# A change to a kernel

A Trainium2 kernel in raw Bass. Each change is traced through the code before it is run; then its result is given, and at the end why.

## The inputs

From the reference program:

~~~python
kernel_name = 'mk_adaln_d1_jaxref_r4_08ee38'
~~~

The reference program's inputs, by name, type and shape:

~~~text
L0_attn_x: float32 [4, 1024, 256]
L0_attn_wq: float32 [256, 256]
L0_attn_bq: float32 [256]
L0_attn_wk: float32 [256, 256]
L0_attn_bk: float32 [256]
L0_attn_wv: float32 [256, 256]
L0_attn_bv: float32 [256]
L0_attn_wg: float32 [256, 256]
L0_attn_bg: float32 [256]
L0_attn_wo: float32 [256, 256]
L0_attn_bo: float32 [256]
L0_attn_wd: float32 [16, 256]
L0_attn_bd: float32 [16]
L0_attn_gamma: float32 [256]
L0_attn_beta: float32 [256]
L0_ffn_norm_weight: float32 [256]
L0_ffn_router_w: float32 [8, 256]
L0_ffn_sw1: float32 [256, 1024]
L0_ffn_sb1: float32 [1024]
L0_ffn_sw2: float32 [1024, 256]
L0_ffn_sb2: float32 [256]
L0_ffn_ew1: float32 [8, 256, 1024]
L0_ffn_eb1: float32 [8, 1024]
L0_ffn_ew2: float32 [8, 1024, 256]
L0_ffn_eb2: float32 [8, 256]
L0_c: float32 [4, 256]
L0_wmod: float32 [256, 1536]
~~~

## The kernel

This version passes the check below. Parts that the changes do not touch are left out, as marked.

~~~python
from contextlib import ExitStack
import numpy as np
import concourse.bass as bass
from concourse import mybir
F32 = mybir.dt.float32
BF16 = mybir.dt.bfloat16
I32 = mybir.dt.int32
U32 = mybir.dt.uint32
ALU = mybir.AluOpType
ACT = mybir.ActivationFunctionType
AX = mybir.AxisListType
P = 128
B, T, E = 4, 1024, 256
H = 16
HD = E // H
NT = B * T // P
TB = T // P
KC = E // P
NE = 8
HID = 1024
HC = HID // P
# ... lines 22 to 39 left out
OPEN = 1
SLOTS = 2 * B * T + NE * P
NTILE = SLOTS // P
def constants():
# ... lines 44 to 51 left out
    ident = np.eye(P, dtype=f)
    relu = np.maximum(np.arange(P)[:, None] - np.arange(P)[None, :], 0).astype(f)
    before = (np.arange(P)[:, None] < np.arange(P)[None, :]).astype(f)
    same_head = (np.arange(P)[:, None] // HD == np.arange(P)[None, :] // HD).astype(f) / f(HD)
    hi, lo = (k // 8 * 8).astype(f), (k % 8).astype(f)
    one = np.ones(T, f)
    kext = (np.stack([one] + [hi] * 3 + [lo] * 3 + [one] * 3).view(np.uint32) >> 16).astype(np.uint16)
# ... lines 59 to 67 stand in the diff
    def __init__(self, eng, sem, alone=None):
        self.eng, self.sem, self.n, self.base, self.alone = eng, sem, 0, 0, alone
    def start(self, base):
        self.base, self.n = base, 0
# ... lines 72 to 75 left out
    def apart(self, ins):
        self.n += 1
        ins.then_inc(self.sem, 1)
        self.eng.wait_ge(self.sem, self.alone(self.eng, self.base + self.n))
def build(nc, a, out, dbg=None, upto=99):
    ctx = ExitStack()
    with ctx:
        def sb(name, shape, dt=F32):
            return ctx.enter_context(nc.sbuf_tensor(name, shape, dt))
        def sem(name):
            return ctx.enter_context(nc.semaphore(name))
        def dram(name, shape, dt=F32):
            return nc.dram_tensor(name, shape, dt).ap() if not dbg else nc.dram_tensor(name, shape, dt, kind="ExternalOutput").ap()
        qkS = dram("qkS", [B, 2, 3, E, T], BF16)
        qeS = dram("qeS", [B, H, N_EXT, T], BF16)
        vS = dram("vS", [B, P, TB, H * 32])
        gS = dram("gS", [B, E, T])
        oS = dram("oS", [B, E, T])
        ldS = dram("ldS", [B, H])
# ... lines 95 to 102 stand in the diff
        hib = [t[:, :] for t in bank]
        max_ps = hib[0:2]
        out_ps = hib[2:4]
        X = sb("X", [P, NT, E])
        W = sb("W", [P, NE, 2, 2048])
        ident = sb("ident", [P, P])
        ones = sb("ones", [P, P])
        relu_t = sb("relu_t", [P, P])
        head_avg = sb("head_avg", [P, P])
        wT = sb("wT", [P, 5, KC, E])
        rows = sb("rows", [P, 4, B, E])
# ... lines 114 to 124 left out
        def region(e, k, n, dt=F32):
            ap = W[:, :, :, :].rearrange("p e w x -> p (e w x)")[:, e * 4096 + k:e * 4096 + k + n]
            return ap if dt == F32 else ap.bitcast(dt)
# ... lines 128 to 158 left out
        misc = sb("misc", [P, 4, E])
        qrow = misc[0:H, :, :].rearrange("p k e -> p (k e)")
# ... lines 161 to 198 left out
        PR, MK, OH1, OH2, P2, MM, TOT, EXC, POS = (route(i) for i in range(9))
# ... lines 200 to 205 left out
        ntf = region(4, 2816, NE)
        nti = region(4, 2824, NE, I32)
        tinc = region(4, 2832, NE)
        tslot = region(4, 2840, NE)
        etf = region(4, 2848, 80)
# ... lines 211 to 228 stand in the diff
        Yt = [wT[:, 4, i, :] for i in range(2)]
# ... lines 230 to 237 stand in the diff
        s_wtr = sem("weights_transposed")
        s_wev = sem("weights_copied")
        s_ce = sem("c_exp")
        s_sc = sem("c_silu")
# ... lines 242 to 255 left out
        s_vev = sem("v_copied")
        s_gate = sem("gate_made")
        s_cosm = sem("rope_cos_part")
        s_rr = sem("roped")
# ... lines 260 to 262 left out
        s_p3 = sem("part3")
# ... lines 264 to 266 left out
        s_mean = sem("h_mean")
        s_z16 = sem("decay_logit")
        s_zb = sem("decay_z")
# ... lines 270 to 281 left out
        s_mc = sem("max_combined")
# ... lines 283 to 299 left out
        s_gt = sem("gated")
# ... lines 301 to 305 left out
        s_nst = sem("n_stored")
        s_ntr = sem("n_transposed")
        s_nT = sem("n_copied")
# ... lines 309 to 312 left out
        s_g2 = sem("shared_down")
        s_g2m = sem("shared_scaled")
        s_g2e = sem("shared_added")
        s_c3 = sem("front_a_chain")
        s_c3b = sem("front_b_chain")
# ... lines 318 to 336 stand in the diff
        s_xtr = sem("x_tile_transposed")
        s_xT = sem("x_tile_copied")
        s_u2 = sem("expert_up_half")
        s_hn = sem("hidden_copied")
        s_htr = sem("hidden_transposed")
        s_hr = sem("hidden_relu")
# ... lines 343 to 354 stand in the diff
            if not isinstance(count, int):
                if eng not in count_reg:
                    count_reg[eng] = eng.alloc_register(f"count{len(count_reg)}")
                eng.reg_add(count_reg[eng], count, 0)
                count = count_reg[eng]
            eng.wait_ge(s_ones, 1)
            return count
# ... lines 362 to 364 left out
        def _(sp):
            for opened in (s_ldo, s_pout, s_gout, s_vout, s_qeo, s_od[0], s_od[1], s_mrow):
                sp.nop().then_inc(opened, OPEN)
            def cst(dst, src):
                sp.dma_start(dst, src).then_inc(s_cst, 16)
# ... lines 370 to 397 left out
            with sp.Fori(0, B) as b:
                for c in range(4):
                    w, oc = c // 2, c % 2
                    sp.wait_ge(s_p3, OPEN + 4 * b + c + 1)
                    sp.dma_start(qkS[bass.ds(b, 1), w, :, P * oc:P * oc + P, :].rearrange("o k p t -> p (o k) t"),
                                 pb[:, c, :, :]).then_inc(s_pout, 16)
                sp.wait_ge(s_gate, OPEN + 4 * b + 4)
# ... lines 405 to 407 left out
                sp.wait_ge(s_vev, OPEN + 4 * b + 4)
# ... lines 409 to 413 left out
                for r0, r1, src in ((0, 3, 0), (3, 6, 0), (6, 9, 3)):
                    sp.dma_start(qeS[bass.ds(b, 1), :, r0:r1, :].rearrange("o h r t -> h (o r) t"),
                                 qeb[:, src:src + 3, :]).then_inc(s_qeo, 16)
            sp.wait_ge(s_ldo, OPEN + 16 * B)
            sp.dma_start(LDb[:, :], ldS.rearrange("b h -> (b h)").unsqueeze(0).broadcast_to([P, B * H])).then_inc(s_ldb, 16)
# ... lines 419 to 422 left out
            for i in range(4):
                for h in range(GH):
                    sp.dma_start(stackK[i][ROW_M:ROWS_FAR, h, :], a["c_kext"].bitcast(BF16)).then_inc(s_kx, 16)
            def load_stack(b, hg):
                for j in range(6):
                    for w, part, st in ((0, Q_PART[j], stackQ[hg]), (1, K_PART[j], stackK[hg])):
                        src = qkS[bass.ds(b, 1), w, part, 64 * hg:64 * hg + 64, :].rearrange("o (h d) t -> d (o h) t", d=HD)
# ... lines 430 to 472 left out
            def store_inverses(b0, b1, count):
                sp.dma_start(rS[b0:b1, :, :].rearrange("b h (q x) -> (h q) b x", x=P), sums[:, b0:b1, :]).then_inc(s_ro, 16)
                sp.wait_ge(s_ro, count)
            def load3(b):
                sp.dma_start(OT, oS[bass.ds(b, 1), :, :].rearrange("o (c p) t -> p (o c) t", p=P)).then_inc(s_ot, 16)
                for h in range(H):
                    sp.dma_start(RB[HD * (h % 8):HD * (h % 8) + HD, h // 8, :],
                                 rS[bass.ds(b, 1), h, :].broadcast_to([HD, T])).then_inc(s_rb, 16)
                sp.dma_start(GT, gS[bass.ds(b, 1), :, :].rearrange("o (c p) t -> p (o c) t", p=P)).then_inc(s_ot, 16)
            def guarded(b, last):
                for hg in range(HG):
# ... lines 484 to 489 left out
                    if last and hg == 3:
# ... lines 491 to 495 left out
                        sp.dma_start(sb2_row, a["L0_ffn_sb2"].unsqueeze(0).broadcast_to([P, E])).then_inc(s_sw, 16)
                        sp.dma_start(nw_row, a["L0_ffn_norm_weight"].unsqueeze(0).broadcast_to([P, E])).then_inc(s_sw, 16)
# ... lines 498 to 501 left out
            def body3(b, last):
# ... lines 503 to 506 left out
                sp.dma_start(nS[bass.ds(b * T, T), :].rearrange("(t p) e -> p t e", p=P), H2).then_inc(s_nst, 16)
# ... lines 508 to 511 left out
            sp.wait_ge(s_inv, 2)
            store_inverses(B - 1, B, 32)
            with sp.Fori(1, B - 1) as b:
                body3(b, False)
# ... lines 516 to 533 stand in the diff
                         a["L0_ffn_eb2"].rearrange("e o -> (e o)").unsqueeze(0).broadcast_to([P, NE * E])).then_inc(s_eb2, 16)
            sp.wait_ge(s_tix, 1)
            sp.wait_ge(s_nst, 16 * B)
            load_expert(4)
            load_expert(5)
# ... lines 539 to 552 stand in the diff
            g = nc.gpsimd
            for opened in (s_cosm, s_dec, s_qe):
                pool.nop().then_inc(opened, OPEN)
            chain = Chain(pool, s_pool, apart)
            g.memset(ones[:, :], 1.0).then_inc(s_ones, 1)
            pool.wait_ge(s_cst, 16 * build.n_cst)
            POOL_CH = 8
            with pool.Fori(0, B) as b:
                chain.start(b * POOL_CH)
                for c in range(4):
                    pool.wait_ge(s_qkev, 8 * b + 2 * c + 2)
                    if c:
                        pool.wait_ge(s_rr, OPEN + 4 * b + c)
# ... lines 566 to 572 left out
                pool.wait_ge(s_qeo, apart(pool, OPEN + 48 * b))
# ... lines 574 to 580 left out
                g.nop().then_inc(s_qe, 1)
# ... lines 582 to 596 left out
            def pool3(b):
                chain.start(POOL3 + 2 * b)
                bb = bass.ds(b, 1)
                if not isinstance(b, int):
                    pool.wait_ge(s_g2e, apart(pool, OPEN + 4 * b - 4))
                chain.apart(g.tensor_tensor(gabo, rows[:, 0, bb, :].rearrange("p o e -> p (o e)"), bo_row[:, :], ALU.mult))
                xb = X[:, bass.ds(b * TB, TB), :]
                g.tensor_tensor(xb, xb, gabo.unsqueeze(1).broadcast_to([P, TB, E]), ALU.add).then_inc(s_xbo, 1)
                pool.wait_ge(s_h2, b + 1)
                chain.apart(g.tensor_tensor(gbsb, rows[:, 3, bb, :].rearrange("p o e -> p (o e)"), sb2_row, ALU.mult))
                g.tensor_tensor(xb, xb, gbsb.unsqueeze(1).broadcast_to([P, TB, E]), ALU.add).then_inc(s_xsb, 1)
            POOL3 = B * POOL_CH
            pool.wait_ge(s_sw, 64)
# ... lines 610 to 653 stand in the diff
            for opened in (s_relu, s_hT):
                act.nop().then_inc(opened, OPEN)
            act.wait_ge(s_wev, 6)
            s.activation(cE, smallT[:, 48:56].rearrange("p (c b) -> p c b", c=KC), ACT.Exp, scale=-1.0).then_inc(s_ce, 1)
            act.wait_ge(s_var, 1)
            s.activation(tmpB[:, :], tmpA[:, :], ACT.Sqrt).then_inc(s_sq, 1)
            with act.Fori(0, B) as b:
                for half in range(2):
                    for fc in range(KC):
                        n = 2 * half + fc
                        act.wait_ge(s_tr, apart(act, OPEN + 4 * b + n + 1))
                        if n == 0:
                            act.wait_ge(s_proj, OPEN + 17 * b)
                            act.wait_ge(s_mean, apart(act, OPEN + b))
# ... lines 668 to 671 left out
                def part1(c):
                    act.wait_ge(s_rr, OPEN + 4 * b + c + 1)
                    if c == 0:
                        act.wait_ge(s_pout, OPEN + 64 * b)
                    s.copy(pb[:, c, 0, :], rope_r[:, c % 2, :]).then_inc(s_p1, 1)
                def part2(c):
                    act.wait_ge(s_r1, 4 * b + c + 1)
                    s.copy(pb[:, c, 1, :], rope_r[:, c % 2, :]).then_inc(s_p2, 1)
                for j in range(8):
# ... lines 681 to 683 left out
                    if j == 0:
                        act.wait_ge(s_rr, OPEN + 4 * b)
                        act.wait_ge(s_cosm, OPEN + 4 * b)
                    s.activation(qs[:, c, 512 * half:512 * half + 512], hib[j % 4], ACT.Identity,
                                 bias=fcol[:, 2 * w + oc:2 * w + oc + 1], scale=0.25 if w == 0 else 1.0).then_inc(s_qkev, 1)
# ... lines 689 to 693 left out
                for j in range(8, 12):
                    act.wait_ge(s_proj, OPEN + 17 * b + j + 1)
                    if j == 8:
                        act.wait_ge(s_gate, OPEN + 4 * b)
                    oc, half = (j - 8) // 2, j % 2
                    s.activation(ge[:, j - 8, :], hib[j % 4], ACT.Exp, bias=fcol[:, 6 + oc:7 + oc], scale=-1.0).then_inc(s_gexp, 1)
# ... lines 700 to 704 left out
                act.wait_ge(s_zb, OPEN + b + 1)
                s.activation(lt[:, 1:2], lt[:, 0:1], ACT.Exp, scale=-1.0).then_inc(s_e16, 1)
                act.wait_ge(s_pd, b + 1)
                s.activation(lt[:, 3:4], lt[:, 2:3], ACT.Exp, scale=-8.0 * LN2).then_inc(s_e16, 1)
# ... lines 709 to 713 left out
            def out_copy(gr, qh):
                act.wait_ge(s_pv, BLOCKS * gr + 8 * qh + 8 + 4)
                act.wait_ge(s_od[qh], OPEN + 128 * gr)
                s.copy(Os[qh], out_ps[qh]).then_inc(s_oev, 1)
            def act_slot(b, hg):
                gr = base_of(b) + hg
                for i in range(GH):
                    hcol = b * H + (GH * hg + i)
                    s.activation(Dec[hg % 2][:, i, :], relu_t[:, :], ACT.Exp, scale=LDb[:, bass.ds(hcol, 1)]).then_inc(s_dect, 1)
# ... lines 723 to 729 left out
            act.nop().then_inc(s_exp, 2)
            act.nop().then_inc(s_oev, 2)
            with act.Fori(0, B) as b:
                for hg in range(HG):
                    if hg < 2:
                        act.wait_ge(s_dec, apart(act, OPEN + 16 * base_of(b)))
                    else:
                        act.wait_ge(s_dec, apart(act, OPEN + 16 * (base_of(b) + hg - 1)))
                    act_slot(b, hg)
            def act_shared(b):
                for half in range(2):
                    for hc in range(HC):
                        n = HC * half + hc
                        act.wait_ge(s_g1, 16 * b + n + 1)
                        if hc == 0:
                            act.wait_ge(s_g2, OPEN + 4 * b + 2 * half)
                        s.activation(HT[:, hc, :], hib[n % 2], ACT.Relu, bias=sb1c[:, hc:hc + 1]).then_inc(s_relu, 1)
            def act3b(b):
                for n in range(4):
                    act.wait_ge(s_ntr, 4 * b + n + 1)
                    half, fc = n // 2, n % 2
                    s.copy(NTr[:, fc, 512 * half:512 * half + 512], low[n]).then_inc(s_nT, 1)
# ... lines 752 to 757 left out
            s.activation(PR.rearrange("p t e -> p (t e)"), LG[:, :, :].rearrange("p t e -> p (t e)"), ACT.Exp, scale=-1.0).then_inc(s_ex4, 1)
            act_shared(B - 1)
            def x_copy(i, it, u):
                act.wait_ge(s_xtr, OPEN + i + 1)
                if not (isinstance(i, int) and i < 2):
                    act.wait_ge(s_u2, 2 * i - 2)
                s.copy(XT[u % 2].rearrange("p c t -> p (c t)"), hib[2 + u % 2][:, 0:KC * P]).then_inc(s_xT, 1)
            def relu(i, u, e):
                act.wait_ge(s_htr, apart(act, i + 1))
                if not (isinstance(i, int) and i < 2):
                    act.wait_ge(s_d, apart(act, i - 1))
                for hc in range(HC):
                    s.activation(Ht[u % 2][:, hc, :], low[2 + hc // 4][:, P * (hc % 4):P * (hc % 4) + P], ACT.Relu,
                                 bias=smallT[:, bass.ds(e * HC + 56 + hc, 1)]).then_inc(s_hr, 1)
            def act5(it, first, last):
                for u in range(4):
                    i = 4 * it + u
                    e = act.value_load(ET[0:1, bass.ds(i, 1)], min_val=0, max_val=NE - 1)
                    if not last or u + 2 < 4:
                        x_copy(i + 2, it, u + 2)
                    relu(i, u, e)
            act.wait_ge(s_pos, 1)
            x_copy(0, 0, 0)
            x_copy(1, 0, 1)
            act5(0, True, False)
# ... lines 783 to 792 stand in the diff
            for i in range(5):
                dve.wait_ge(s_wtr, i + 1)
                v.tensor_copy(wT[:, i, :, :].rearrange("p c e -> p (c e)"), (low + hib)[i]).then_inc(s_wev, 1)
            dve.wait_ge(s_wtr, 6)
            v.tensor_copy(smallT[:, :], hib[1][:, 0:56 + NE * HC]).then_inc(s_wev, 1)
# ... lines 798 to 804 left out
            for c in range(KC):
                for b in range(B):
                    v.tensor_scalar(scB[:, c, b, :], ones[:, :], scT[:, c, b:b + 1], None, ALU.mult).then_inc(s_sc, 1)
# ... lines 808 to 811 left out
            for n in range(8):
                b, half = n // 2, n % 2
                dve.wait_ge(s_mod, n + 2)
                v.tensor_copy(rows[:, 2 * half:2 * half + 2, b, :], low[n % 4].rearrange("p (k e) -> p k e", k=2)).then_inc(s_modc, 1)
# ... lines 816 to 843 left out
            def batch(b, per):
                chain.start(base1 + b * per)
                for t in range(TB):
                    tt = b * TB + t
# ... lines 848 to 854 left out
                v.tensor_scalar(mean2[:, :], mean2[:, :], 1.0 / T, None, ALU.mult).then_inc(s_mean, 1)
                def rest2(c):
                    dve.wait_ge(s_p2, 4 * b + c + 1)
                    v.tensor_tensor(pb[:, c, 2, :], rope_r[:, c % 2, :], pb[:, c, 1, :], ALU.subtract).then_inc(s_p3, 1)
                for c in range(4):
                    dve.wait_ge(s_qkev, apart(dve, 8 * b + 2 * c + 2))
# ... lines 861 to 985 left out
            def tail(b):
# ... lines 987 to 989 left out
                for n in range(4):
# ... lines 991 to 995 left out
                    xx = X[:, bass.ds(b * TB + 2 * n, 2), :]
# ... lines 997 to 1008 left out
                dve.wait_ge(s_nst, 16 * b)
                dve.wait_ge(s_ntr, 4 * b)
# ... lines 1011 to 1034 left out
            def dve_shared(b, n0, n1):
                dve.wait_ge(s_xsb, b + 1)
                for n in range(n0, n1):
                    dve.wait_ge(s_g2, OPEN + 4 * b + n + 1)
                    u = U[:, n % 2, :].rearrange("p (t e) -> p t e", t=2)
                    v.tensor_tensor(u, hib[2 + n % 2].rearrange("p (t e) -> p t e", t=2),
                                    rows[:, 3, bass.ds(b, 1), :].broadcast_to([P, 2, E]), ALU.mult).then_inc(s_g2m, 1)
                    dve.wait_ge(s_g2m, OPEN + 4 * b + n + 1)
                    xx = X[:, bass.ds(b * TB + 2 * n, 2), :]
                    v.tensor_tensor(xx, xx, u, ALU.add).then_inc(s_g2e, 1)
            def dve3b(b):
                dve.wait_ge(s_lg, b + 1)
                v.tensor_copy(LG[:, bass.ds(b * TB, TB), :].rearrange("p t e -> p (t e)"), hib[3][:, 0:TB * NE]).then_inc(s_lgc, 1)
# ... lines 1048 to 1058 left out
            with dve.Fori(1, B - 1) as b:
                tail(b)
                dve_shared(b - 1, 0, 2)
                front_a(b + 1)
                dve_shared(b - 1, 2, 4)
                front_b(b + 1)
                dve3b(b)
            tail(B - 1)
# ... lines 1067 to 1073 stand in the diff
            c5(v.reciprocal(PR.rearrange(flat), PR.rearrange(flat)))
            src = PR
            for k, OH in ((0, OH1), (1, OH2)):
                m, ix = m12[:, k, :], i12[:, k, :]
                c5(v.tensor_reduce(m, src, AX.X, ALU.max))
                c5(v.tensor_tensor(MK, src, m.unsqueeze(2).broadcast_to([P, NT, NE]), ALU.is_equal))
                c5(v.tensor_tensor(MK, MK, eidx, ALU.mult))
                c5(v.tensor_reduce(ix, MK, AX.X, ALU.min))
                c5(v.tensor_tensor(OH, eidx, ix.unsqueeze(2).broadcast_to([P, NT, NE]), ALU.is_equal))
                if k == 0:
                    c5(v.scalar_tensor_tensor(P2.rearrange(flat), OH.rearrange(flat), -2.0, PR.rearrange(flat), ALU.mult, ALU.add))
                    src = P2
            v.tensor_tensor(MM.rearrange(flat), OH1.rearrange(flat), OH2.rearrange(flat), ALU.add).then_inc(s_m4, 1)
# ... lines 1087 to 1092 left out
            dve.wait_ge(s_pe4, 1)
# ... lines 1094 to 1099 left out
            c5(v.tensor_copy(ntf, nti))
            c5(v.tensor_tensor_scan(tinc, one32[:, 0:NE], ntf, 0.0, ALU.mult, ALU.add))
            c5(v.tensor_tensor(tslot, tinc, ntf, ALU.subtract))
            c5(v.tensor_scalar(tslot, tslot, float(P), None, ALU.mult))
            c5(v.tensor_tensor(EXC, EXC, tslot.unsqueeze(1).broadcast_to([P, NT, NE]), ALU.add))
            c5(v.tensor_tensor(POS.rearrange(flat), low[0][:, 0:NT * NE], EXC.rearrange(flat), ALU.add))
            for k, OH in ((0, OH1), (1, OH2)):
# ... lines 1107 to 1121 stand in the diff
                    if half == 0 and not (isinstance(i, int) and i < 2):
                        dve.wait_ge(s_htr, i - 1)
                    v.tensor_copy(Hn[u % 2][:, 512 * half:512 * half + 512], low[half]).then_inc(s_hn, 1)
            def result(i, it, u, e):
# ... lines 1126 to 1132 stand in the diff
                for u in range(4):
                    i = 4 * it + u
                    e = dve.value_load(ET[0:1, bass.ds(i, 1)], min_val=0, max_val=NE - 1)
                    if not last or u + 1 < 4:
                        hidden(i + 1, u + 1)
                    result(i, it, u, e)
            dve.wait_ge(s_pos, 1)
            dve.wait_ge(s_eb2, 16)
            hidden(0, 0)
            dve5(0, False)
# ... lines 1143 to 1162 stand in the diff
            for opened in (s_g2, s_xtr, s_tr, s_proj):
                pe.nop().then_inc(opened, OPEN)
            pe.wait_ge(s_cst, 16 * build.n_cst)
            banks = low + hib
# ... lines 1167 to 1190 left out
            def project(b, j):
                dst = hib[j % 4]
# ... lines 1193 to 1196 left out
                elif j < 16:
                    for k in range(2):
                        tt = 2 * (j - 12) + k
# ... lines 1200 to 1205 left out
            with pe.Fori(0, B) as b:
                for half in range(2):
                    for fc in range(KC):
                        n = 2 * half + fc
                        for k in range(4):
                            tt = 4 * half + k
                            pe.wait_ge(s_xh, TB * b + tt + 1)
# ... lines 1213 to 1216 left out
                for j in range(17):
                    if j == 0:
                        pe.wait_ge(s_hT, OPEN + 4 * b + 4)
                        pe.wait_ge(s_vev, OPEN + 4 * b)
                        pe.wait_ge(s_zb, OPEN + b)
# ... lines 1222 to 1225 left out
                    elif j == 16:
                        pe.wait_ge(s_vev, OPEN + 4 * b + 1)
                        pe.wait_ge(s_mean, OPEN + b + 1)
                    project(b, j)
            pe.wait_ge(s_hT, OPEN + 4 * B)
            pe.wait_ge(s_vev, OPEN + 4 * B)
            pe.wait_ge(s_zb, OPEN + B)
# ... lines 1233 to 1309 left out
            def pe3(b):
                pe.wait_ge(s_gt, b + 1)
                for n in range(4):
                    if n == 0:
                        pe.wait_ge(s_nT, 4 * b)
                    for k in range(2):
                        tt = 2 * n + k
# ... lines 1317 to 1323 stand in the diff
                    for hc in range(HC):
                        n = HC * half + hc
                        if n >= 2:
                            pe.wait_ge(s_relu, OPEN + 16 * b + n - 1)
                        else:
                            pe.wait_ge(s_relu, OPEN + 16 * b)
# ... lines 1330 to 1335 stand in the diff
                        if n == 0:
                            pe.wait_ge(s_g2m, OPEN + 4 * b)
                            pe.wait_ge(s_lgc, b + 1)
                        elif n >= 2:
                            pe.wait_ge(s_g2m, OPEN + 4 * b + n - 1)
                        for k in range(2):
                            for hc in range(HC):
# ... lines 1343 to 1348 stand in the diff
                for n in range(4):
                    half, fc = n // 2, n % 2
                    for k in range(4):
                        ins = t.transpose(low[n][:, P * k:P * k + P], H2[:, 4 * half + k, P * fc:P * fc + P], ident[:, :])
                    ins.then_inc(s_ntr, 1)
                pe.wait_ge(s_nT, 4 * b + 4)
                pe.wait_ge(s_g2m, OPEN + 4 * b)
# ... lines 1356 to 1365 left out
            with pe.Fori(1, B - 1) as b:
                pe3(b)
                pe_shared(b - 1)
                head_stats(b + 1)
                pe3b(b)
# ... lines 1371 to 1384 stand in the diff
                    pe.wait_ge(s_xT, i - 1)
                for c in range(KC):
                    ins = t.transpose(hib[2 + u % 2][:, P * c:P * c + P], Xg[u % 2][:, P * c:P * c + P], ident[:, :])
# ... lines 1388 to 1393 stand in the diff
                    else:
                        pe.wait_ge(s_hn, 2 * i + half - 1)
                    for c in range(KC):
                        ins = t.matmul(low[half], XT[u % 2][:, c, :], W[:, bass.ds(e, 1), 0, 1024 * c + 512 * half:1024 * c + 512 * half + 512].rearrange("p o x -> p (o x)"),
                                       start=c == 0, stop=c == KC - 1)
                    ins.then_inc(s_u2, 1)
            def hidden_turn(i, u):
                if isinstance(i, int) and i == 0:
                    pass
                else:
                    pe.wait_ge(s_hr, HC * i)
# ... lines 1405 to 1409 left out
            def down(i, u, e):
                if not (isinstance(i, int) and i < 2):
                    pe.wait_ge(s_y, i - 1)
                for hc in range(HC):
                    pe.wait_ge(s_hr, HC * i + hc + 1)
# ... lines 1415 to 1419 left out
            def pe5(it, last):
                e = [expert_of(4 * it + u) for u in range(4 if last else 5)]
                for u in range(4):
                    i = 4 * it + u
                    if not last or u + 2 < 4:
                        x_turn(i + 2, it + (u + 2) // 4, (u + 2) % 4)
                    hidden_turn(i, u)
                    if not last or u + 1 < 4:
# ... lines 1428 to 1440 stand in the diff
def names():
    return ["L0_attn_x", "L0_attn_wq", "L0_attn_bq", "L0_attn_wk", "L0_attn_bk", "L0_attn_wv", "L0_attn_bv",
            "L0_attn_wg", "L0_attn_bg", "L0_attn_wo", "L0_attn_bo", "L0_attn_wd", "L0_attn_bd", "L0_attn_gamma",
# ... lines 1444 to 1457 left out
~~~

## The check

Each version is built for the chip and then run in the instruction-level simulator with its race detector on. The run must end, and the outputs must be finite and agree with the reference within bounds. A version can fail by a data race, a semaphore race, a deadlock, NaN or inf, wrong values, a read of memory that it has not written, or a refusal by the build. The simulator fills memory that was never written with NaN and refuses most reads of bytes that still belong to an earlier tile.

## Change 1, to the kernel above

~~~diff
--- before.py
+++ after.py
@@ -59,9 +59,11 @@
     qrow = np.broadcast_to(k.astype(f), (H, T)).copy()
     eidx = np.broadcast_to(np.tile(np.arange(NE) - NE, NT).astype(f), (P, NT * NE)).copy()
     tile = np.broadcast_to(np.arange(NTILE).astype(f), (P, NTILE)).copy()
-    token = (np.arange(NT)[None, :] * P + np.arange(P)[:, None]).astype(np.int32)
+    lane = np.broadcast_to(np.arange(P).astype(f), (P, P)).copy()
+    place = np.broadcast_to((np.arange(2 * NT) + 1).astype(f), (P, 2 * NT)).copy()
+    part = np.stack([np.arange(P), np.arange(P) + P + 2 * B * T], axis=1).astype(f)
     return {"c_cos": cos, "c_sin": np.ascontiguousarray(sin), "c_ident": ident, "c_relu": relu, "c_before": before,
-            "c_head": same_head, "c_kext": kext, "c_qrow": qrow, "c_token": token, "c_eidx": eidx, "c_tile": tile}
+            "c_head": same_head, "c_kext": kext, "c_qrow": qrow, "c_lane": lane, "c_place": place, "c_part": part, "c_eidx": eidx, "c_tile": tile}
 def max_items(place):
     return min(NMAX, -(-NMAX * (place + 1) // PLACES))
 class Chain:
@@ -95,8 +97,7 @@
         sS = dram("sS", [B, H, T])
         rS = dram("rS", [B, H, T])
         nS = dram("nS", [B * T, E])
-        tokS = dram("tokS", [SLOTS, 1], I32)
-        yS = dram("yS", [SLOTS, E])
+        yS = dram("yS", [2 * B * T + P, E])
         bank = [ctx.enter_context(nc.psum_tensor(f"bank{i}", [P, 512], F32)) for i in range(4, 8)]
         score_ps = [ctx.enter_context(nc.psum_tensor(f"score{i}", [P, 2, 512], F32)) for i in range(2)]
         low = [score_ps[0][:, 0, :], score_ps[0][:, 1, :], score_ps[1][:, 0, :], score_ps[1][:, 1, :]]
@@ -211,18 +212,25 @@
         eidx = region(5, 0, 256).rearrange("p (t e) -> p t e", e=NE)
         before = region(5, 256, P)
         tile_no = region(5, 384, NTILE)
-        zero_t = region(5, 512, P, I32)
-        tokn = region(5, 640, P, I32)
-        tokf = region(5, 768, P)
+        lane = region(5, 1680, P)
+        place = region(5, 1808, 2 * NT).rearrange("p (k t) -> p k t", k=2)
+        part = region(5, 1872, 2)
+        TC = 8
+        one_a = [region(5, 2048 + 512 * i, 512, BF16).rearrange("p (j x) -> p j x", j=TC) for i in range(4)]
+        one_b = [x.bitcast(BF16).rearrange("p (j v x) -> p j v x", j=TC, v=2) for x in
+                 (region(5, 512, 576), region(5, 1088, 576), misc[:, :, :].rearrange("p k e -> p (k e)")[:, 0:576],
+                  wT[:, 2:4, :, :].rearrange("p w c e -> p (w c e)")[:, 0:576])]
+        QF, RF = (region(4, 2960 + 64 * i, 64).rearrange("p (k t) -> p k t", k=2) for i in range(2))
+        POSI, QI, RI = (region(4, 3088 + 64 * i, 64, I32).rearrange("p (k t) -> p k t", k=2) for i in range(3))
+        unused, dest, token = (region(4, 3280 + NTILE * i, NTILE) for i in range(3))
+        sums4 = region(4, 3496, 2 * NTILE)
         st_words = st6[:, :, :].rearrange("p t s -> p (t s)")
         WG = mv1[:, :, :].rearrange("p t k -> p k t")
-        POSI = st_words[:, 72:136].bitcast(I32).rearrange("p (k t) -> p k t", k=2)
         ET = sb("ET", [P, 80], I32)
         TIX = st_words[:, 0:NTILE].bitcast(I32)
-        TK = sb("TK", [P, NT], I32)
+        DIX = st_words[:, NTILE:2 * NTILE].bitcast(I32)
         GI = sb("GI", [P, 4], I32)
-        SC = sb("SC", [P, 3, 4], I32)
-        PC = sb("PC", [P, 2, TB], I32)
+        DI = sb("DI", [P, 4], I32)
         Hn = [wT[:, 0:2, :, :].rearrange("p w c e -> p (w c e)"), csT[:, 1, :]]
         Ht = [wT[:, 2:4, :, :].rearrange("p w c e -> p (w c e)"), csT[:, 0, :]]
         Ht = [h.rearrange("p (c t) -> p c t", c=HC) for h in Ht]
@@ -230,8 +238,7 @@
         Xg = [misc[:, i, :] for i in range(2)]
         XT = [misc[:, 2 + i, :].rearrange("p (c t) -> p c t", c=KC) for i in range(2)]
         eb2r = rows[:, 0:2, :, :].rearrange("p k b e -> p (k b) e")
-        Yg = [[region(0, 256 * (2 * i + k), 256) for k in range(2)] for i in range(4)]
-        Vg = [region(1, 256 * i, 256) for i in range(4)]
+        Yb = [[region(2 * i + k, 0, 2048).rearrange("p (t e) -> p t e", t=TB) for k in range(2)] for i in range(2)]
         s_x = [sem(f"x_loaded{b}") for b in range(B)]
         s_cst = sem("constants_loaded")
         s_ones = sem("ones_set")
@@ -318,19 +325,17 @@
         s_c3c = sem("tail_chain")
         s_xsb = sem("x_plus_shared_bias")
         s_rc = sem("routing_tables_loaded")
-        s_wl = sem("expert_weights_loaded")
+        s_wl = [sem(f"expert_weights_loaded{e}") for e in range(NE)]
+        s_ready = sem("experts_ready")
         s_pe4 = sem("routing_counts")
         s_ex4 = sem("routing_exp")
-        s_z4 = sem("slot_table_zeroed")
-        s_zt = sem("zero_tile")
         s_m4 = sem("choice_made")
         s_pos = sem("positions_ready")
-        s_sc4 = sem("scatter_index_staged")
-        s_scat = sem("tokens_scattered")
-        s_tokl = sem("slot_tokens_loaded")
-        s_tokf = sem("slot_tokens_float")
-        s_tokt = sem("slot_tokens_transposed")
         s_tix = sem("slot_tokens_ready")
+        s_ob = sem("slot_marks")
+        s_tm = sem("slot_table_parts")
+        s_yl = [sem(f"results_loaded{i}") for i in range(2)]
+        s_w0 = sem("first_choice_weighted")
         s_eb2 = sem("expert_bias_loaded")
         s_gi = sem("gather_index_staged")
         s_gx = [sem(f"tokens_gathered{i}") for i in range(2)]
@@ -343,12 +348,10 @@
         s_d = sem("expert_down")
         s_y = sem("y_copied")
         s_yo = [sem(f"y_stored{i}") for i in range(2)]
-        s_pc = sem("combine_index_staged")
-        s_yg = [sem(f"y_gathered{i}") for i in range(4)]
-        s_v1 = sem("combined")
         s_fin = sem("x_final")
         s_out = sem("x_stored")
         s_c5 = sem("dve_chain5")
+        s_c6 = sem("dve_chain6")
         block = ctx.enter_context(nc.Block())
         count_reg = {}
         def apart(eng, count):
@@ -516,18 +519,16 @@
             body3(B - 1, True)
             def load_expert(e):
                 for k, src in ((0, a["L0_ffn_ew1"][e].rearrange("(c p) h -> p c h", p=P)), (1, a["L0_ffn_ew2"][e].rearrange("(c p) o -> p c o", p=P))):
-                    sp.dma_start(W[:, e, k, :].rearrange("p (c h) -> p c h", c=src.shape[1]), src).then_inc(s_wl, 16)
+                    sp.dma_start(W[:, e, k, :].rearrange("p (c h) -> p c h", c=src.shape[1]), src).then_inc(s_wl[e], 16)
             sp.wait_ge(s_gt, B)
             sp.dma_start(region(5, 0, 256), a["c_eidx"]).then_inc(s_rc, 16)
             sp.dma_start(before, a["c_before"]).then_inc(s_rc, 16)
             sp.dma_start(tile_no, a["c_tile"]).then_inc(s_rc, 16)
-            sp.dma_start(TK[:, :], a["c_token"]).then_inc(s_rc, 16)
+            sp.dma_start(lane, a["c_lane"]).then_inc(s_rc, 16)
+            sp.dma_start(place.rearrange("p k t -> p (k t)"), a["c_place"]).then_inc(s_rc, 16)
+            sp.dma_start(part, a["c_part"]).then_inc(s_rc, 16)
             for e in range(4):
                 load_expert(e)
-            sp.wait_ge(s_zt, 1)
-            sp.dma_start(tokS.rearrange("(i p) o -> i (p o)", p=P), zero_t[0:NTILE, :]).then_inc(s_z4, 16)
-            sp.wait_ge(s_scat, 16 * 2 * NT)
-            sp.dma_start(tokn[0:NTILE, :], tokS.rearrange("(i p) o -> i (p o)", p=P)).then_inc(s_tokl, 16)
             sp.wait_ge(s_xsb, B)
             sp.wait_ge(s_woev, 4 * B)
             sp.dma_start(eb2r.rearrange("p e o -> p (e o)"),
@@ -539,14 +540,18 @@
             sp.wait_ge(s_g2, OPEN + 4 * B)
             load_expert(6)
             load_expert(7)
-            with sp.Fori(0, NTILE // 4) as it:
-                for u in range(4):
-                    sp.wait_ge(s_y, 4 * it + u + 1)
-                    sp.dma_start(yS[bass.ds(it * (4 * P) + u * P, P), :], Yt[u % 2]).then_inc(s_yo[u % 2], 16)
-            with sp.Fori(0, B) as b:
-                sp.wait_ge(s_fin, TB * b + TB)
-                sp.dma_start(out[bass.ds(b, 1), :, :].rearrange("o (t p) e -> p (o t) e", p=P),
-                             X[:, bass.ds(b * TB, TB), :]).then_inc(s_out, 16)
+            for i in range(2):
+                sp.wait_ge(s_yo[i], 16 * NTILE // 2)
+            def load_results(b):
+                for k in range(2):
+                    sp.dma_start(Yb[b % 2][k], yS[(k * B + b) * T:(k * B + b) * T + T, :].rearrange("(t p) e -> p t e", p=P)).then_inc(s_yl[b % 2], 16)
+            load_results(0)
+            load_results(1)
+            for b in range(B):
+                sp.wait_ge(s_fin, b + 1)
+                sp.dma_start(out[b].rearrange("(t p) e -> p t e", p=P), X[:, TB * b:TB * b + TB, :]).then_inc(s_out, 16)
+                if b + 2 < B:
+                    load_results(b + 2)
             sp.wait_ge(s_out, 16 * B)
         @block.gpsimd
         def _(pool):
@@ -610,44 +615,46 @@
             pool3(0)
             with pool.Fori(1, B) as b:
                 pool3(b)
-            pool.wait_ge(s_gt, B)
-            g.memset(zero_t, 0).then_inc(s_zt, 1)
-            pool.wait_ge(s_z4, 16)
-            pool.wait_ge(s_rc, 64)
-            pool.wait_ge(s_pos, 1)
-            with pool.Fori(0, NT // 4) as it:
-                g.tensor_copy(SC[:, 0:2, :], POSI[:, :, bass.ds(it * 4, 4)]).then_inc(s_sc4, 1)
-                g.tensor_copy(SC[:, 2, :], TK[:, bass.ds(it * 4, 4)]).then_inc(s_sc4, 1)
-                pool.wait_ge(s_sc4, apart(pool, 2 * it + 2))
+            def stage_indices(dst, src, tile, count):
+                g.tensor_copy(dst[:, :], src[:, bass.ds(tile, 4)]).then_inc(s_gi, 1)
+                pool.wait_ge(s_gi, apart(pool, count) if not isinstance(count, int) else count)
+            def gather(u):
+                g.indirect_dma_start(out=Xg[u % 2], out_offset=None, in_=nS[:, :],
+                                     in_offset=bass.IndirectOffsetOnAxis(ap=GI[:, u:u + 1].bitcast(U32), axis=0)).then_inc(s_gx[u % 2], 16)
+            def scatter(u):
+                g.indirect_dma_start(out=yS[:, :], out_offset=bass.IndirectOffsetOnAxis(ap=DI[:, u:u + 1].bitcast(U32), axis=0),
+                                     in_=Yt[u % 2], in_offset=None).then_inc(s_yo[u % 2], 16)
+            def relay(e):
+                pool.wait_ge(s_wl[e], 32)
+                pool.nop().then_inc(s_ready, 1)
+            pool.wait_ge(s_tix, 1)
+            stage_indices(GI, TIX, 0, 1)
+            gather(0)
+            gather(1)
+            for e in range(NE):
+                relay(e)
+            for u in (2, 3):
+                pool.wait_ge(s_xtr, OPEN + u - 1)
+                gather(u)
+            def pool5(it, last):
+                pool.wait_ge(s_xtr, OPEN + 4 * it + 4)
+                if not last:
+                    stage_indices(GI, TIX, 4 * it + 4, 2 * it + 2)
+                    stage_indices(DI, DIX, 4 * it, 2 * it + 3)
+                else:
+                    stage_indices(DI, DIX, 4 * it, 2 * it + 2)
                 for u in range(4):
-                    for k in range(2):
-                        g.indirect_dma_start(out=tokS[:, :], out_offset=bass.IndirectOffsetOnAxis(ap=SC[:, k, u:u + 1].bitcast(U32), axis=0),
-                                             in_=SC[:, 2, u:u + 1], in_offset=None).then_inc(s_scat, 16)
-                pool.wait_ge(s_scat, 128 * it + 128)
-            pool.wait_ge(s_tix, 1)
-            pool.wait_ge(s_nst, 16 * B)
-            pool.wait_ge(s_g2, OPEN + 4 * B)
-            with pool.Fori(0, NTILE // 4) as it:
-                pool.wait_ge(s_xtr, OPEN + 4 * it)
-                g.tensor_copy(GI[:, :], TIX[:, bass.ds(it * 4, 4)]).then_inc(s_gi, 1)
-                pool.wait_ge(s_gi, apart(pool, it + 1))
-                for u in range(4):
-                    if u >= 2:
-                        pool.wait_ge(s_xtr, apart(pool, OPEN + 4 * it + u - 1))
-                    g.indirect_dma_start(out=Xg[u % 2], out_offset=None, in_=nS[:, :],
-                                         in_offset=bass.IndirectOffsetOnAxis(ap=GI[:, u:u + 1].bitcast(U32), axis=0)).then_inc(s_gx[u % 2], 16)
-            for i in range(2):
-                pool.wait_ge(s_yo[i], 16 * NTILE // 2)
-            with pool.Fori(0, B) as b:
-                pool.wait_ge(s_v1, OPEN + TB * b)
-                g.tensor_copy(PC[:, :, :], POSI[:, :, bass.ds(b * TB, TB)]).then_inc(s_pc, 1)
-                pool.wait_ge(s_pc, apart(pool, b + 1))
-                for t in range(TB):
-                    if t >= 4:
-                        pool.wait_ge(s_v1, apart(pool, OPEN + TB * b + t - 3))
-                    for k in range(2):
-                        g.indirect_dma_start(out=Yg[t % 4][k], out_offset=None, in_=yS[:, :],
-                                             in_offset=bass.IndirectOffsetOnAxis(ap=PC[:, k, t:t + 1].bitcast(U32), axis=0)).then_inc(s_yg[t % 4], 16)
+                    if not last:
+                        if u >= 2:
+                            pool.wait_ge(s_xtr, apart(pool, OPEN + 4 * it + 3 + u))
+                        gather(u)
+                    pool.wait_ge(s_y, apart(pool, 4 * it + u + 1))
+                    scatter(u)
+                for i in range(2):
+                    pool.wait_ge(s_yo[i], 32 * it + 32)
+            with pool.Fori(0, NTILE // 4 - 1) as it:
+                pool5(it, False)
+            pool5(NTILE // 4 - 1, True)
         @block.scalar
         def _(act):
             s = nc.scalar
@@ -783,10 +790,16 @@
             with act.Fori(1, NTILE // 4 - 1) as it:
                 act5(it, False, False)
             act5(NTILE // 4 - 1, False, True)
+            with act.Fori(0, B // 2) as ib:
+                for j in range(2):
+                    act.wait_ge(s_yl[j], apart(act, 32 * ib + 32))
+                    for t in range(TB):
+                        ins = s.activation(Yb[j][0][:, t, :], Yb[j][0][:, t, :], ACT.Identity, scale=WG[:, 0, bass.ds(2 * TB * ib + TB * j + t, 1)])
+                    ins.then_inc(s_w0, 1)
         @block.vector
         def _(dve):
             v = nc.vector
-            for opened in (s_p3, s_gate, s_vev, s_rr, s_g2e, s_v1, s_mean, s_zb, s_g2m, s_mc):
+            for opened in (s_p3, s_gate, s_vev, s_rr, s_g2e, s_mean, s_zb, s_g2m, s_mc):
                 dve.nop().then_inc(opened, OPEN)
             chain = Chain(dve, s_dve)
             dve.wait_ge(s_cst, 16 * build.n_cst)
@@ -1067,7 +1080,7 @@
             dve_shared(B - 2, 0, 4)
             dve3b(B - 1)
             c5 = Chain(dve, s_c5)
-            dve.wait_ge(s_rc, 64)
+            dve.wait_ge(s_rc, 96)
             dve.wait_ge(s_ex4, 1)
             flat = "p t e -> p (t e)"
             c5(v.tensor_scalar(PR.rearrange(flat), PR.rearrange(flat), 1.0, None, ALU.add))
@@ -1107,15 +1120,44 @@
                 c5(v.tensor_tensor(MK, OH, POS, ALU.mult))
                 c5(v.tensor_reduce(pf[:, k, :], MK, AX.X, ALU.add))
             c5(v.tensor_copy(POSI, pf))
+            c5(v.tensor_scalar(QI, POSI, 7, None, ALU.arith_shift_right))
+            c5(v.tensor_scalar(RI, POSI, P - 1, None, ALU.bitwise_and))
+            c5(v.tensor_copy(QF, QI))
+            c5(v.tensor_copy(RF, RI))
             c5(v.tensor_scalar(etf[:, 0:NTILE], tile_no, tinc[:, 0:1], None, ALU.is_ge))
             for e in range(1, NE - 1):
                 c5(v.scalar_tensor_tensor(etf[:, 0:NTILE], tile_no, tinc[:, e:e + 1], etf[:, 0:NTILE], ALU.is_ge, ALU.add))
             v.tensor_copy(ET[:, 0:NTILE], etf[:, 0:NTILE]).then_inc(s_pos, 1)
-            dve_shared(B - 1, 0, 4)
-            dve.wait_ge(s_tokl, 16)
-            v.tensor_copy(tokf[0:NTILE, :], tokn[0:NTILE, :]).then_inc(s_tokf, 1)
-            dve.wait_ge(s_tokt, 1)
-            v.tensor_copy(TIX, low[2][:, 0:NTILE]).then_inc(s_tix, 1)
+            def slot_marks(c):
+                k, t0 = c * TC // NT, c * TC % NT
+                if c >= 4:
+                    dve.wait_ge(s_tm, c - 3)
+                ob = one_b[c % 4]
+                c5(v.tensor_tensor(one_a[c % 4], lane.unsqueeze(1).broadcast_to([P, TC, P]),
+                                   RF[:, k, t0:t0 + TC].unsqueeze(2).broadcast_to([P, TC, P]), ALU.is_equal))
+                c5(v.tensor_tensor(ob[:, :, 1, :], tile_no.unsqueeze(1).broadcast_to([P, TC, NTILE]),
+                                   QF[:, k, t0:t0 + TC].unsqueeze(2).broadcast_to([P, TC, NTILE]), ALU.is_equal))
+                c5(v.tensor_scalar(ob[:, :, 0, :], ob[:, :, 1, :], part[:, 0:1], None, ALU.mult))
+                v.tensor_tensor(ob[:, :, 1, :], ob[:, :, 1, :], place[:, k, t0:t0 + TC].unsqueeze(2).broadcast_to([P, TC, NTILE]), ALU.mult).then_inc(s_ob, 1)
+            dve.wait_ge(s_nst, 16 * B)
+            dve.wait_ge(s_ntr, 4 * B)
+            dve.wait_ge(s_xsb, B)
+            slot_marks(0)
+            slot_marks(1)
+            dve_shared(B - 1, 0, 2)
+            for c in range(2, 2 * NT // TC):
+                slot_marks(c)
+            dve.wait_ge(s_tm, 2 * NT // TC)
+            c5(v.tensor_copy(sums4, low[2][:, 0:2 * NTILE]))
+            c5(v.scalar_tensor_tensor(dest, sums4[:, NTILE:2 * NTILE], float(P), sums4[:, 0:NTILE], ALU.mult, ALU.add))
+            c5(v.tensor_scalar(unused, sums4[:, NTILE:2 * NTILE], 0.5, part[:, 1:2], ALU.is_lt, ALU.mult))
+            c5(v.tensor_scalar(token, dest, float(-P), 0.0, ALU.add, ALU.max))
+            c5(v.scalar_tensor_tensor(dest, dest, float(-P), unused, ALU.add, ALU.add))
+            c5(v.tensor_copy(DIX, dest))
+            c5(v.tensor_scalar(unused, token, float(B * T), float(-B * T), ALU.is_ge, ALU.mult))
+            c5(v.tensor_tensor(token, token, unused, ALU.add))
+            v.tensor_copy(TIX, token).then_inc(s_tix, 1)
+            dve_shared(B - 1, 2, 4)
             def hidden(i, u):
                 for half in range(2):
                     dve.wait_ge(s_u2, 2 * i + half + 1)
@@ -1126,7 +1168,7 @@
                 dve.wait_ge(s_d, i + 1)
                 if u >= 2:
                     dve.wait_ge(s_yo[u % 2], 32 * it + 16)
-                else:
+                elif not isinstance(it, int) or it > 0:
                     dve.wait_ge(s_yo[u % 2], 32 * it)
                 v.tensor_tensor(Yt[u % 2], hib[u % 2][:, 0:E], eb2r[:, bass.ds(e, 1), :].rearrange("p o e -> p (o e)"), ALU.add).then_inc(s_y, 1)
             def dve5(it, last):
@@ -1143,20 +1185,18 @@
             with dve.Fori(1, NTILE // 4 - 1) as it:
                 dve5(it, False)
             dve5(NTILE // 4 - 1, True)
-            base6 = c5.n
-            with dve.Fori(0, B) as b:
-                c5.start(base6 + b * 2 * TB)
-                for t in range(TB):
-                    tt = b * TB + t
-                    y0, y1, vv = Yg[t % 4][0], Yg[t % 4][1], Vg[t % 4]
-                    dve.wait_ge(s_yg[t % 4], 64 * b + (64 if t >= 4 else 32))
-                    c5(v.tensor_scalar(vv, y0, WG[:, 0, bass.ds(tt, 1)], None, ALU.mult))
-                    ins = v.scalar_tensor_tensor(vv, y1, WG[:, 1, bass.ds(tt, 1)], vv, ALU.mult, ALU.add)
-                    ins.then_inc(s_v1, 1)
-                    dve.wait_ge(s_v1, OPEN + TB * b + t + 1)
-                    c5(v.tensor_tensor(vv, vv, rows[:, 3, bass.ds(b, 1), :].rearrange("p o e -> p (o e)"), ALU.mult))
-                    xx = X[:, bass.ds(tt, 1), :].rearrange("p o e -> p (o e)")
-                    v.tensor_tensor(xx, xx, vv, ALU.add).then_inc(s_fin, 1)
+            with dve.Fori(0, B // 2) as ib:
+                for j in range(2):
+                    y0, y1 = Yb[j]
+                    dve.wait_ge(s_w0, 2 * ib + j + 1)
+                    for t in range(TB):
+                        ins = v.scalar_tensor_tensor(y1[:, t, :], y1[:, t, :], WG[:, 1, bass.ds(2 * TB * ib + TB * j + t, 1)], y0[:, t, :], ALU.mult, ALU.add)
+                    ins.then_inc(s_c6, 1)
+                    dve.wait_ge(s_c6, 4 * ib + 2 * j + 1)
+                    v.tensor_tensor(y1, y1, rows[:, 3, bass.ds(2 * ib + j, 1), :].broadcast_to([P, TB, E]), ALU.mult).then_inc(s_c6, 1)
+                    dve.wait_ge(s_c6, 4 * ib + 2 * j + 2)
+                    xx = X[:, bass.ds(2 * TB * ib + TB * j, TB), :]
+                    v.tensor_tensor(xx, xx, y1, ALU.add).then_inc(s_fin, 1)
         @block.tensor
         def _(pe):
             t = nc.tensor
@@ -1317,7 +1357,7 @@
                         for c in range(KC):
                             ins = t.matmul(low[n][:, E * k:E * k + E], OT[:, c, P * tt:P * tt + P], wT[:, 4, c, :], start=c == 0, stop=c == KC - 1)
                     ins.then_inc(s_wo, 1)
-            def pe_shared(b):
+            def pe_shared(b, between=lambda place: None):
                 pe.wait_ge(s_sw, 64)
                 pe.wait_ge(s_gst, b + 2 if not isinstance(b, int) else B)
                 for half in range(2):
@@ -1330,6 +1370,7 @@
                         for c in range(KC):
                             ins = t.matmul(hib[n % 2], sw1[:, c, P * hc:P * hc + P], NTr[:, c, 512 * half:512 * half + 512], start=c == 0, stop=c == KC - 1)
                         ins.then_inc(s_g1, 1)
+                        between(n)
                     pe.wait_ge(s_relu, OPEN + 16 * b + 8 * half + 8)
                     for m in range(2):
                         n = 2 * half + m
@@ -1343,6 +1384,7 @@
                                 ins = t.matmul(hib[2 + n % 2][:, E * k:E * k + E], HT[:, hc, P * (2 * m + k):P * (2 * m + k) + P], sw2[:, hc, :],
                                                start=hc == 0, stop=hc == HC - 1)
                         ins.then_inc(s_g2, 1)
+                        between(2 * HC + n)
             def pe3b(b):
                 pe.wait_ge(s_n, b + 1)
                 pe.wait_ge(s_woev, 4 * b + 4)
@@ -1371,14 +1413,24 @@
             pe3(B - 1)
             pe_shared(B - 2)
             pe3b(B - 1)
-            pe.wait_ge(s_m4, 1)
-            pe.wait_ge(s_nT, 4 * B)
-            mm = MM.rearrange("p t e -> p (t e)")
-            t.matmul(low[0][:, 0:NT * NE], before, mm, start=True, stop=True)
-            t.matmul(low[1][:, 0:NT * NE], ones[:, :], mm, start=True, stop=True).then_inc(s_pe4, 1)
-            pe_shared(B - 1)
-            pe.wait_ge(s_tokf, 1)
-            t.transpose(low[2][:, 0:NTILE], tokf[0:NTILE, :], ident[0:NTILE, 0:NTILE]).then_inc(s_tokt, 1)
+            def counts():
+                pe.wait_ge(s_m4, 1)
+                pe.wait_ge(s_nT, 4 * B)
+                mm = MM.rearrange("p t e -> p (t e)")
+                t.matmul(low[0][:, 0:NT * NE], before, mm, start=True, stop=True)
+                t.matmul(low[1][:, 0:NT * NE], ones[:, :], mm, start=True, stop=True).then_inc(s_pe4, 1)
+            def slot_table(c):
+                pe.wait_ge(s_ob, c + 1)
+                for j in range(TC):
+                    ins = t.matmul(low[2][:, 0:2 * NTILE], one_a[c % 4][:, j, :], one_b[c % 4][:, j, :, :].rearrange("p v x -> p (v x)"),
+                                   start=c == 0 and j == 0, stop=c == 2 * NT // TC - 1 and j == TC - 1)
+                ins.then_inc(s_tm, 1)
+            def routing(place):
+                if place == HC - 1:
+                    counts()
+                for c in {2 * HC + 1: (0, 1), HC + 5: (2, 3), 2 * HC + 2: (4, 5, 6, 7)}.get(place, ()):
+                    slot_table(c)
+            pe_shared(B - 1, routing)
             def x_turn(i, it, u):
                 pe.wait_ge(s_gx[u % 2], 32 * it + (16 if u % 4 < 2 else 32))
                 if not (isinstance(i, int) and i < 2):
@@ -1388,6 +1440,8 @@
                 ins.then_inc(s_xtr, 1)
             def up(i, u, e):
                 pe.wait_ge(s_xT, i + 1)
+                if isinstance(i, int) and i < 5:
+                    pe.wait_ge(s_ready, e + 1)
                 for half in range(2):
                     if isinstance(i, int) and i == 0:
                         pass
@@ -1428,13 +1482,13 @@
                         up(i + 1, u + 1, e[u + 1])
                     down(i, u, e[u])
             pe.wait_ge(s_pos, 1)
-            pe.wait_ge(s_wl, 32 * NE)
             pe.wait_ge(s_g2e, OPEN + 4 * B)
             pe.wait_ge(s_tix, 1)
             x_turn(0, 0, 0)
             x_turn(1, 0, 1)
             up(0, 0, expert_of(0))
             pe5(0, False)
+            pe.wait_ge(s_ready, NE)
             with pe.Fori(1, NTILE // 4 - 1) as it:
                 pe5(it, False)
             pe5(NTILE // 4 - 1, True)
~~~

### Trace

1. Hunks in order.
- Constants: `c_token` out; `c_lane`, `c_place`, `c_part` in.
- DRAM: `tokS` out; `yS` becomes [8320, 256].
- Regions 4 and 5 of `W`: `lane`, `place`, `part`, `one_a`, `one_b` (two in region 5, one in `misc`, one in `wT[:,2:4]`), `QF..RI`, `unused/dest/token`, `sums4`; `DIX`, `DI`.
- `Yb` over regions 0 to 3.
- Semaphores: `s_wl[e]`, `s_ready`, `s_ob`, `s_tm`, `s_yl`, `s_w0`, `s_c6`.
- SP: six `s_rc` loads, result loads, per-batch store.
- Pool: gather and scatter loop, relay; waits on `s_nst`, `s_g2` removed.
- ACT: final scaling by `WG[:,0]`.
- DVE: slot marks, index arithmetic, `dve_shared(B-1)` split, new combine.
- PE: `between` hook, `counts`, `slot_table` into `low[2]`, `s_ready` waits.

2. Layout. NT=32, NTILE=72. Region 5: `tile_no` 384-456, `one_b` 512-1664, `lane` 1680-1808, `place` to 1872, `part` to 1874, `one_a` 2048-4096. `one_b` holds 8×2×72 = 1152 bf16 = 576 words. Region 4: QF 2960 up to `sums4` 3496+144 = 3640, after `etf` ends at 2928. No overlap. `st_words` 0:144: `POSI` used 72:136 before; `st6`'s shape is left out, so 144 words cannot be confirmed. Experts 4 and 5 load after `s_tix`, which follows every read of these regions; ACT's write of `PR` precedes through `s_ex4`.

3. Order of PE hooks in `pe_shared(3)`. Places run 0..7, 16, 17, 8..15, 18, 19. `counts` at 7; tables 0,1 at 17; 2,3 at 13; 4..7 at 18. The order is c = 0..7, with `start` on the first only. Output 144 fp32 fits one bank, and no other matmul touches `low[2]` in that span. `counts` waits `s_nT ≥ 16`, covering ACT's last read of `low[2]`.

4. Deadlock between DVE and PE? `s_m4` comes before DVE's first need of PE in `pe_shared(3)`. DVE waits `s_pe4` (place 7), then marks 0,1, then `dve_shared(3,0,2)` needs `s_g2 ≥ 1+12+2`, raised just before `between(17)`. PE then waits `s_ob ≥ 1, 2`, already issued. Marks 2,3 follow with no `s_tm` wait; PE takes them at 13. Mark 4 waits `s_tm ≥ 1`, mark 7 `s_tm ≥ 4`, met at 13. PE n=2 waits `s_g2m ≥ 14`, n=3 `≥ 15`: both from `dve_shared(3,0,2)`. At 18 PE takes tables 4..7, DVE sees `s_tm = 8`, raises `s_tix`, then needs `s_g2` 16, 17. No cycle.

5. Aliases of `one_b[2]` (`misc`) and `one_b[3]` (`wT[:,2:4]`). Later users: `Xg` gathers wait `s_tix`, after `s_tm = 8`; `XT[0]` follows `s_xtr` and `Ht[0]` follows `s_htr`, later still. Earlier users of `misc`, `wT[2:4]` and region 5's upper half are partly in lines left out; the new waits on `s_nst`, `s_ntr`, `s_xsb` stand before the first mark. The definitions of `U`, `HT`, `NTr`, `sw1`, `sw2` are left out, so an overlap with `misc` cannot be tested. The removed pool wait `s_g2 ≥ 17` before gathers into `misc[:,0:2]` matters: PE's n=3 down-matmul can now run after `s_tix`, reading `HT`, `sw2`, while DVE writes `U` in `dve_shared(3,2,4)`. `one_b[2]` is written into `misc` words 0-576 already mid-`pe_shared`, so the exposure is the same unseen question.

6. Same-engine order on DVE. In `slot_marks` the three `c5` steps wait each; the last instruction writes `ob[:,:,1,:]` after the third read it, chained. Rewrites of slot c%4 wait `s_tm ≥ c-3`. `unused` is rewritten after `dest` read it, chained. `DIX` is copied under `c5` before `s_tix`. `TIX`/`DIX` over `st6`: its earlier reads precede `s_n`/`s_nst` in left-out lines.

7. Values. Token at partition p, column t, choice k: sums are p and k·32+t+1 ≤ 64, both exact in bf16. dest = 128·place + p − 128 = k·4096 + t·128 + p, matching `yS[(k*B+b)*T ...]`. Unused slots: dest = 0 − 128 + p + 128 + 8192 = 8192+p, unique in one DMA, max 8319. token = max(dest−128, 0), less 4096 when ≥ 4096; unused gives 0. Every row below 8192 is written once if positions are unique, and only these are loaded.

8. Spare rows. Two scatters on different semaphores may both write row 8192+p: tile i waits `s_y ≥ i+1`, and `result(i)` waits only for the scatter of tile i−2. Tiles i−1 and i are therefore unordered writers when both have the same unused partition. The trailing tiles, up to about 8 of 72, are wholly unused and write all 128 spare rows. The Trainium skill, "DMA: Bandwidth & Descriptors", states that two DMAs on one queue are not ordered. But any two consecutive scatters also name `yS[:, :]` as destination; whether the detector tracks indexed rows or the whole AP is not shown. Scatters of `tokS` in the old code ran unordered on disjoint rows, so whole-AP tracking is not in use; either rows are tracked, which flags the spare rows, or nothing is.

9. Pool loop. Prologue: `s_gi` 1; gathers 0,1; relay; gathers 2,3 wait `s_xtr ≥ 2, 3`. Relay of expert 6,7 needs `s_g2 = 17`, reachable. it=0: wait `s_xtr ≥ 5` (x_turn 0..3). In `pe5(0)`: u=0 x_turn(2), u=1 x_turn(3); needs gathers 2,3 only. Then `GI` restaged, all four gathers done. u=0: gather tile 4, wait `s_y ≥ 1`, scatter 0. u=2: wait `s_xtr ≥ 6` (x_turn 4, at PE u=2, after down(1)); `s_y ≥ 3` needs `s_yo[0] ≥ 16`, issued. u=3: `s_xtr ≥ 7`, x_turn(5), after down(2), which waits `s_y ≥ 1`. Fine. Last it=17: `s_xtr ≥ 73` = 1+72; `s_gi` 36 = 1+34+1; `s_yo` 576 = 16·36.

10. Semaphore ambiguity. `s_gx[0]`: gather 4 is issued after x_turn(3), so after the wait for 32. `s_yo[0]`: scatter 2 follows `s_y ≥ 3`, after DVE's wait for 16; SP's 576 is final. `s_wl[e]` 32 and `s_rc` 96 are totals. `s_yl[j]`: loads for b+2 follow `s_fin ≥ b+1`, after ACT's wait at 32. `s_ready` rises in order; PE's wait `e+1` uses a register value followed by waits on other semaphores, and the later `s_ready ≥ 8` is on the same semaphore four tiles on. `up(0..4)` have integer i, and `down` follows each.

11. Final stage. `Yb` overwrites experts 0-3 after `s_yo` 576, after the last `down`. Reloading `Yb[j]` waits `s_fin`. `s_w0` and `s_c6` counts match: 4 and 8. `nS` gathers are covered by DVE's `s_nst` wait through `s_tix`. `hib[2]` x_turn waits `s_g2e`.

12. Weighing. Counts, indices and banks close. The one unordered pair on printed lines is step 8: consecutive scatters writing spare rows 8192+p from tiles with unused slots, never read afterwards. The riskiest ordered access, the gather into `misc`, closes by `pool.wait_ge(s_tix, 1)`. With trailing empty tiles nearly certain for 8192 assignments in 9216 slots, adjacent scatters overlap on every schedule, and a write-write race on `yS` is the forecast, with a pass next if indexed writes go untracked.

Verdict before the run: it fails with a data race (chance of passing: 45 in 100).

### Result

The version failed with a data race.

~~~text
RaceCondition: Single-core race (core 0)
WRITE(yS) without proper synchronization with prior op WRITE(yS) that updates y_stored0 to 560, but this WRITE only waited on y_stored0 >= 544. Both are SDMA packets (numbered per (queue, engine) ring, over the whole run, in the order their producers registered them): prior is packet #140 on SWDGE queue 0 (qPoolDynamic) engine 0; current is packet #141 on SWDGE queue 0 (qPoolDynamic) engine 0: same ring (engine 0), but no packet from #140 up to (not including) #141 carries DMB or WB, and a bit on the later packet itself orders nothing before it. Remedy: DMB or WB on the earlier packet (or one  [cut]
Prior Instruction I-1759 :  PL DMACopy out=[dt.float32@yS_set:[[256, 8320], [1, 256]]] in=[dt.float32@wT_set+2048:[[2560, 128], [1, 256]], dt.uint32@DI_set:[[4, 128], [1, 1]], R[Pool_last_index_1757]] queue=qPoolDynamic mode=Copy oob_is_err=True cce_op=AluOpType.bypass single_packet=False ant_dge_precooked=False  update:S[y_stored0]+=16
Current Instruction I-1764 :  PL DMACopy out=[dt.float32@yS_set:[[256, 8320], [1, 256]]] in=[dt.float32@wT_set+2304:[[2560, 128], [1, 256]], dt.uint32@DI_set+1:[[4, 128], [1, 1]], R[Pool_last_index_1762]] queue=qPoolDynamic mode=Copy oob_is_err=True cce_op=AluOpType.bypass single_packet=False ant_dge_precooked=False  update:S[y_stored1]+=16
~~~

## Trying a fix

Step 8 found it. I-1759 is the scatter of tile 68, the 35th on `y_stored0` (560); I-1764 scatters tile 69 after `y_stored0 >= 544`. Both write spare rows 8192+p, since `part[:, 1:2]` ignores the tile. Separate rows per tile mend this and keep scatters overlapping. The message is cut.

~~~diff
--- before.py
+++ after.py
@@ -98,5 +98,5 @@
         rS = dram("rS", [B, H, T])
         nS = dram("nS", [B * T, E])
-        yS = dram("yS", [2 * B * T + P, E])
+        yS = dram("yS", [2 * B * T + NTILE * P, E])
         bank = [ctx.enter_context(nc.psum_tensor(f"bank{i}", [P, 512], F32)) for i in range(4, 8)]
         score_ps = [ctx.enter_context(nc.psum_tensor(f"score{i}", [P, 2, 512], F32)) for i in range(2)]
@@ -1151,5 +1151,6 @@
             c5(v.tensor_copy(sums4, low[2][:, 0:2 * NTILE]))
             c5(v.scalar_tensor_tensor(dest, sums4[:, NTILE:2 * NTILE], float(P), sums4[:, 0:NTILE], ALU.mult, ALU.add))
-            c5(v.tensor_scalar(unused, sums4[:, NTILE:2 * NTILE], 0.5, part[:, 1:2], ALU.is_lt, ALU.mult))
+            c5(v.tensor_scalar(token, tile_no, float(P), part[:, 1:2], ALU.mult, ALU.add))
+            c5(v.scalar_tensor_tensor(unused, sums4[:, NTILE:2 * NTILE], 0.5, token, ALU.is_lt, ALU.mult))
             c5(v.tensor_scalar(token, dest, float(-P), 0.0, ALU.add, ALU.max))
             c5(v.scalar_tensor_tensor(dest, dest, float(-P), unused, ALU.add, ALU.add))
~~~

An unused slot of tile i now goes to row 8192 + 128·i + p, at most 17407, inside the 17408 rows of `yS`. No two scatters share a row, used rows stay as they were, and the loads read only rows below 8192. `token` is free until the next line, and the chain orders both steps. The values are exact in fp32. The main risk is a second fault in the last tiles or in the final stage, whose waits close on the printed lines. Chance of passing: 83 in 100.

The patched version passed the check.

The patched version passes, so overlapping scatters into the spare rows of `yS` were the only fault the check finds here. It was not run on a chip. The patch cures the fault: neighbouring scatters within a group of four stay unordered but write disjoint rows, and no wait is added between them. It gives up DRAM space, as `yS` grows from 8320 to 17408 rows, and adds one chained DVE instruction. The same run covers both hunks; neither was tested alone.

## Why change 1 failed

Two scatters that may be in flight together must name different rows. The Trainium skill, "DMA: Bandwidth & Descriptors", gives the reason: descriptors on one ring start in order, but an earlier write may still be unfinished when a later one lands.

In the passing kernel each tile was stored to its own rows, `yS[bass.ds(it * (4 * P) + u * P, P), :]`, so neighbouring stores needed no order between them.

The result loads read only rows below 8192, so a chip's output would be unaffected by the overlap (not run); only the checker objects.

The trace in hindsight. Steps 8 and 12 overreach in one place: Pool ends each turn with `pool.wait_ge(s_yo[i], 32 * it + 32)`, so tiles i−1 and i are ordered when i is a multiple of 4, and only neighbours inside one group of four are open. Step 8 decided the case, with the right cause. Its open doubt is settled: indexed writes are tracked, likely by row, since the patched version keeps unordered `yS[:, :]` scatters on disjoint rows and passes. Steps 2, 5 and 6 rested on left-out lines (`st6`'s shape and its earlier reads; `U`, `HT`, `sw2` against `misc`). The patch does not touch these, and it passes, which settles them for the simulator only. The trace named no second fault, and none showed.

To carry over. When an indirect scatter sends padding slots to a dump area, check whether two scatters in flight together can name the same row. If they can, give them different dump rows or make the later one wait for the earlier one's full completion count; sharing a queue does not order their writes.
